# A change to a kernel

A Trainium2 kernel in raw Bass. Each change is traced through the code before it is run; then its result is given, and at the end why.

## The inputs

From the reference program:

~~~python
kernel_name = 'mk_prb_d1_jaxref_r4_306c30'
_drawn_inputs = setup_inputs
def setup_inputs(seed: int=0):
    np.random.seed(seed)
    _w = jnp.asarray
    def _L0_attn_setup():
        import jax, jax.numpy as jnp
        import numpy as np
        import math
        NH, NKV, D = (32, 8, 128)
        def _alibi_slopes(n):
            cp2 = 2 ** math.floor(math.log2(n))
            base = 2.0 ** (-8.0 / cp2)
            slopes = base ** np.arange(1, cp2 + 1, dtype=np.float32)
            if cp2 != n:
                extra_base = 2.0 ** (-4.0 / cp2)
                extra = extra_base ** np.arange(1, 1 + 2 * (n - cp2), 2, dtype=np.float32)
                slopes = np.concatenate([slopes, extra])
            return slopes.astype(np.float32)
        key = jax.random.key(seed)
        k1, k2, k3 = jax.random.split(key, 3)
        B, S, H = (4, 256, 1024)
        qkv_out = NH * D + 2 * NKV * D
        return {'hidden_states': jax.random.normal(k1, (B, S, H), jnp.float32) * 0.02, 'w_qkv': jax.random.normal(k2, (H, qkv_out), jnp.float32) * 0.02, 'w_o': jax.random.normal(k3, (NH * D, H), jnp.float32) * 0.02}
    _L0_attn_in = _L0_attn_setup()
    def _L0_ffn_setup():
        import jax, jax.numpy as jnp
        import numpy as np
        RANKS = (8, 16, 32, 64)
        TOPK = 1
        SCALING = 1.0 / 4
        key = jax.random.key(seed)
        ks = jax.random.split(key, 7)
        D_IN, D_OUT, MAX_R, N_RANKS = (1024, 1024, 64, len(RANKS))
        B_, S_ = (4, 512)
        return {'hidden_states': jax.random.normal(ks[0], (B_, S_, D_IN), jnp.float32), 'W': jax.random.normal(ks[1], (D_OUT, D_IN), jnp.float32) * 0.02, 'b': jax.random.normal(ks[2], (D_OUT,), jnp.float32) * 0.02, 'A': jax.random.normal(ks[3], (MAX_R, D_IN), jnp.float32) * 0.02, 'B': jnp.zeros((D_OUT, MAX_R), jnp.float32) + jax.random.normal(ks[4], (D_OUT, MAX_R), jnp.float32) * 0.02, 'gate_w': jax.random.normal(ks[5], (N_RANKS, D_IN), jnp.float32) * 0.02, 'gate_b': jax.random.normal(ks[6], (N_RANKS,), jnp.float32) * 0.02}
    _L0_ffn_in = _L0_ffn_setup()
    _d = {'L0_attn_hidden_states': _L0_attn_in['hidden_states'], 'L0_attn_w_qkv': _L0_attn_in['w_qkv'], 'L0_attn_w_o': _L0_attn_in['w_o'], 'L0_ffn_W': _L0_ffn_in['W'], 'L0_ffn_b': _L0_ffn_in['b'], 'L0_ffn_A': _L0_ffn_in['A'], 'L0_ffn_B': _L0_ffn_in['B'], 'L0_ffn_gate_w': _L0_ffn_in['gate_w'], 'L0_ffn_gate_b': _L0_ffn_in['gate_b']}
    _x0 = _d['L0_attn_hidden_states']
    _d['L0_attn_hidden_states'] = jax.random.normal(jax.random.fold_in(jax.random.key(seed), 1), (4, 512, 1024), dtype=_x0.dtype)
    del _x0
    return _d
def setup_inputs(seed=0):
    import zlib
    import numpy as np
    out = dict(_drawn_inputs(seed))
    spreads = {}
    factors = {'L0_ffn_b': 3.562, 'L0_ffn_gate_b': 25.518}
    for name, (base, spread) in spreads.items():
        noise = np.random.default_rng([zlib.crc32(name.encode()), seed]).standard_normal(out[name].shape)
        drawn = base * np.exp(spread * noise) if base else spread * noise
        out[name] = jnp.asarray(drawn.astype(out[name].dtype))
    for name, factor in factors.items():
        out[name] = (out[name] * factor).astype(out[name].dtype)
    return out
~~~

## The kernel

This version passes the check below. Parts that the changes do not touch are left out, as marked.

~~~python
from contextlib import ExitStack
import numpy as np
import concourse.bass as bass
from concourse import mybir
ALU = mybir.AluOpType
ACT = mybir.ActivationFunctionType
AX = mybir.AxisListType
F32 = mybir.dt.float32
F32R = mybir.dt.float32r
P = 128
HIDDEN = 1024
HEADS = 32
KV_HEADS = 8
G = HEADS // KV_HEADS
D = 128
BATCH = 4
SEQ = 512
TOKENS = BATCH * SEQ
SCALE = float(D) ** -0.5
EPS = 1e-5
RANKS = (8, 16, 32, 64)
R = max(RANKS)
E = len(RANKS)
MASKED = 1e36
AG = R + E
LK = R + 1
PAIRS = BATCH // 2
TT = 8
KT = 4
QT = SEQ // P
NP = QT * (QT + 1) // 2 * P
# ... lines 32 to 38 stand in the diff
LAST = Q3
TOTAL = PAIRS * MATRICES * STEPS
UNITS = BATCH * HEADS
SETS = UNITS // G
def block_program(nc, x, w_all, w_o, w_ag, w_lora, gate_b, consts, out):
    with ExitStack() as ctx:
        base = 16512
        def at(name, offset, shape, dt=F32):
            return nc.alloc_sbuf_tensor_at(name, shape, dt, offset=base + offset)
        def sem(name):
            return ctx.enter_context(nc.semaphore(name))
        K = 1024
        x_hi = at("x_hi", 0, [P, STEPS, KT, SEQ], F32R)
        x_lo = at("x_lo", 56 * K, [P, STEPS, KT, SEQ], F32R)
        x_raw = at("x_raw", 56 * K, [P, STEPS, KT, SEQ])
        w_hi = at("w_hi", 112 * K, [P, 3, 1024], F32R)
        w_lo = at("w_lo", 124 * K, [P, 3, 1024], F32R)
        raw = [at(f"raw{i}", (136 + 8 * i) * K, [P, KT * 512]) for i in range(4)]
        res_a = at("res_a", 168 * K, [P, 4, 512])
        res_b = at("res_b", 176 * K, [P, 4, 512])
        res_hi = at("res_hi", 184 * K, [P, 4, 512], F32R)
# ... lines 60 to 67 stand in the diff
        ag_rows = at("ag_rows", 192 * K + 6528, [P, 1024])
        ag_out = at("ag_out", 192 * K + 10624, [P, TT, AG])
        u_mask = at("u_mask", 192 * K, [P, TT, R])
        u_hi = at("u_hi", 192 * K + 2176, [P, 1024], F32R)
        u_lo = at("u_lo", 192 * K + 6528, [P, 1024], F32R)
        d_hi = at("d_hi", 192 * K, [P, 512], F32R)
        d_lo = at("d_lo", 192 * K + 10624, [P, 512], F32R)
        rest = 192 * K + 12800
        ident = at("ident", rest, [P, P])
        stats = at("stats", rest + 512, [P, 2, 2, 6])
        moments = at("moments", rest + 640, [P, TT, 2])
        rstd = at("rstd", rest + 704, [P, TT])
        root = at("root", rest + 736, [P, TT])
        newton = at("newton", rest + 768, [P, TT])
        shift = at("shift", rest + 800, [P, TT])
        gbias = at("gbias", rest + 832, [P, E])
        gate_buf = at("gate_buf", rest + 864, [P, 2, TT, E])
        gate_col = at("gate_col", rest + 1120, [P, 10, TT])
# ... lines 86 to 90 left out
        q = at("q", 0, [P, 2, 2, SEQ], F32R)
        k = at("k", 8 * K, [P, 2, 2, SEQ], F32R)
        v = at("v", 16 * K, [P, 2, 2, SEQ], F32R)
        wo_raw = at("wo_raw", 24 * K, [P, 2, HIDDEN])
        dist = at("dist", 32 * K, [P, SEQ])
        bias = at("bias", 34 * K, [P, G, SEQ])
        probs = at("probs", 56 * K, [P, 2, NP])
        pt_hi = at("pt_hi", 66 * K, [P, NP], F32R)
        pt_lo = at("pt_lo", 71 * K, [P, NP], F32R)
        wo_hi = [at(f"wo_hi{i}", (76 + 32 * i) * K, [P, G, HIDDEN], F32R) for i in range(2)]
        wo_lo = [at(f"wo_lo{i}", (92 + 32 * i) * K, [P, G, HIDDEN], F32R) for i in range(2)]
        at_hi = at("at_hi", 140 * K, [P, 2, G, SEQ], F32R)
        at_lo = at("at_lo", 156 * K, [P, 2, G, SEQ], F32R)
        acc = at("acc", 172 * K, [P, TT, HIDDEN])
        qk_s = nc.dram_tensor("qk_s", (BATCH, HEADS + KV_HEADS, P, 2, SEQ), F32).ap()
        v_s = nc.dram_tensor("v_s", (BATCH, KV_HEADS, P, 2, QT, D), F32).ap()
        acc_s = nc.dram_tensor("acc_s", (TOKENS, HIDDEN), F32).ap()
        lora_s = nc.dram_tensor("lora_s", (2, LK, HIDDEN), F32).ap()
        banks = [ctx.enter_context(nc.psum_tensor(f"ps{i}", [P, 512], F32)) for i in range(8)]
        ps_c, ps_b, ps_a, ps_t0, ps_t1, ps_o = banks[0:6]
        fill = banks[6:8]
        score_bank = {3: ps_c[:, :], 2: ps_b[:, 0:3 * P], 0: ps_a[:, 0:P], 1: ps_a[:, P:3 * P]}
# ... lines 113 to 119 stand in the diff
        s_std = sem("s_std")
        s_rstd = sem("s_rstd")
        s_xn = sem("s_xn")
        s_xt = sem("s_xt")
        s_x0_hi = sem("s_x0_hi")
        s_x0_lo = sem("s_x0_lo")
        s_x_raw = sem("s_x_raw")
        s_t1 = sem("s_t1")
# ... lines 128 to 136 left out
        s_bank = sem("s_bank")
# ... lines 138 to 143 left out
        s_store_a = sem("s_store_a")
# ... lines 145 to 151 left out
        s_lora_in = sem("s_lora_in")
# ... lines 153 to 164 left out
        s_u_lo = sem("s_u_lo")
# ... lines 166 to 185 left out
        s_acc_in = [sem(f"s_acc_in{i}") for i in range(TT)]
        s_out = [sem(f"s_out{i}") for i in range(TT)]
        def number(pr, m, st):
            return (pr * MATRICES + m) * STEPS + st
        def place(n):
            return n // (MATRICES * STEPS), n // STEPS % MATRICES, n % STEPS
        def bank_of(n, s):
            return banks[4 * (n % 2) + s]
        def by_act(n):
            _, m, st = place(n)
            return m != FFN and st in (0, 2, 3)
# ... lines 197 to 201 left out
        def sums(pr, m):
            return 4 * (pr * MATRICES + m)
        def plain(pr, m):
            return pr * (MATRICES - 1) + m - (m > FFN)
        def stored_h(pr, m, i):
            return 16 * (4 * plain(pr, m) + i)
        def stored(pr, m, i):
            return 16 * (2 * (pr * MATRICES + m) + i)
        def stores_h(pr, m, i):
            return stored_h(pr, m, i) + 16 * 3 * (4 * pr + (min(i, 4) if m == VALUES else 4))
        def stores_r(pr, m, i):
            return stored(pr, m, i) + 16 * 3 * (2 * pr + (min(i, 2) if m == VALUES else 2))
        WEIGHT = (0, 1, 0, 3, 2, 1, 3)
        SUM = {2: 3, 3: 1, 4: 2, 5: 4}
# ... lines 216 to 225 stand in the diff
            return bank[:, :].rearrange("p (k c) -> p k c", k=KT)
        def unit(n):
            pr, rest_ = n // (2 * HEADS), n % (2 * HEADS)
            g, b, h = rest_ // (2 * G), rest_ // G % 2, rest_ % G
# ... lines 230 to 242 left out
            if n % (2 * G) < G or n >= UNITS - 2 * G:
                return None
            return (n // (2 * G) + 1) * G + n % G
        block = ctx.enter_context(nc.Block())
# ... lines 247 to 262 stand in the diff
                sp.dma_start(raw[i][:, :], w_all[m, i]).then_inc(s_raw[i], 16)
# ... lines 264 to 283 stand in the diff
                        sp.wait_ge(s_w_lo, split(number(pr, m, 2), 1))
# ... lines 285 to 303 stand in the diff
                s = n // G
                if n == 0:
                    sp.wait_ge(s_store_h, stores_h(1, VALUES, 0))
                    sp.wait_ge(s_store_a, stores_r(1, VALUES, 0))
                    sp.wait_ge(s_store_b, stores_r(1, VALUES, 0))
                if n == 2 * HEADS:
                    sp.wait_ge(s_store_h, stores_h(2, VALUES, 0))
                    sp.wait_ge(s_store_a, stores_r(2, VALUES, 0))
                    sp.wait_ge(s_store_b, stores_r(2, VALUES, 0))
                if n >= 2:
                    sp.wait_ge(s_scores, 3 * (n - 1))
                if h == 0:
                    sp.dma_start(k[:, s % 2].bitcast(F32), qk_s[pr * 2 + b, HEADS + g]).then_inc(s_k[s % 2], 16)
                sp.dma_start(q[:, n % 2].bitcast(F32), qk_s[pr * 2 + b, g * G + h]).then_inc(s_q[n % 2], 16)
                if h == 0:
                    if n >= 2 * G:
                        sp.wait_ge(s_o, n - G)
                    sp.dma_start(v[:, s % 2].bitcast(F32),
                                 v_s[pr * 2 + b, g].rearrange("p l t d -> p l (t d)")).then_inc(s_v[s % 2], 16)
                c = chunk_in(n)
                if c is not None:
                    if c == 0:
                        sp.wait_ge(s_bank, 4 * (number(PAIRS - 1, LAST, 3) + 1))
                    if c >= 2:
                        sp.wait_ge(s_wo_lo, c - 1)
                    head = c % HEADS
                    sp.dma_start(wo_raw[:, c % 2, :], w_o[bass.ds(head * P, P), :]).then_inc(s_wo_raw[c % 2], 16)
        @block.gpsimd
        def _(pool):
            pool.dma_start(gbias[:, :], gate_b.partition_broadcast(P)).then_inc(s_const, 16)
            pool.dma_start(slopes[:, :], consts[:, SEQ + P:SEQ + P + HEADS]).then_inc(s_const, 16)
            pool.dma_start(lora_raw[0:LK, :], w_lora).then_inc(s_lora_raw, 16)
            def differences(pr, t):
# ... lines 337 to 339 left out
                pool.wait_ge(s_t1, i + 1)
# ... lines 341 to 343 left out
                if pr and t == 0:
                    pool.wait_ge(s_bank, 4 * number(pr, VALUES, 0))
# ... lines 346 to 349 left out
            def store(m, pr, i, j, level, source, signal):
                b = pr * 2 + j
                if m == VALUES:
                    for t in range(QT):
                        pool.dma_start(v_s[b, 4 * i:4 * i + 4, :, level, t, :].rearrange("g p d -> p g d"),
                                       source[:, t, :].rearrange("p (g d) -> p g d", g=4)).then_inc(signal, 16)
                    return
                first = (HEADS if m == KEYS else 8 * QUERIES[m]) + 4 * i
                pool.dma_start(qk_s[b, first:first + 4, :, level, :].rearrange("h p c -> p h c"),
                               source).then_inc(signal, 16)
            def block_of(dram, pr, i, j):
                b = pr * 2 + j
                return dram[bass.ds(b * SEQ, SEQ), i * 512:(i + 1) * 512].rearrange("(t p) c -> p t c", p=P)
            for pr in range(PAIRS):
                for m in range(MATRICES):
                    lo = 3 * plain(pr, m)
                    if m == VALUES:
# ... lines 367 to 373 left out
                    if m == FFN:
                        pool.wait_ge(s_store_a, stores_r(pr, m, 0))
# ... lines 376 to 379 left out
                        pool.dma_start(lora_hi[0:LK, :].bitcast(F32), lora_s[0]).then_inc(s_lora_in, 16)
                        pool.dma_start(lora_lo[0:LK, :].bitcast(F32), lora_s[1]).then_inc(s_lora_in, 16)
                        pool.wait_ge(s_store_b, stores_r(pr, m, 0))
                        pool.dma_start(res_b[:, :, :], block_of(x, pr, 0, 1)).then_inc(s_before_b, 16)
                        pool.wait_ge(s_drain_v, drained(number(pr, m, 1), 3)[1])
                        pool.dma_start(block_of(acc_s, pr, 0, 0), res_a[:, :, :]).then_inc(s_store_a, 16)
                        pool.wait_ge(s_store_a, stores_r(pr, m, 1))
                        pool.dma_start(res_a[:, :, :], block_of(x, pr, 1, 1)).then_inc(s_before_a, 16)
                        pool.wait_ge(s_drain_v, drained(number(pr, m, 4), 3)[1])
                        pool.dma_start(block_of(acc_s, pr, 1, 1), res_a[:, :, :]).then_inc(s_store_a, 16)
                        pool.wait_ge(s_drain_v, drained(number(pr, m, 5), 3)[1])
                        pool.dma_start(block_of(acc_s, pr, 0, 1), res_b[:, :, :]).then_inc(s_store_b, 16)
                        pool.wait_ge(s_store_b, stores_r(pr, m, 1))
                        pool.dma_start(res_b[:, :, :], block_of(x, pr, 1, 0)).then_inc(s_before_b, 16)
                        pool.wait_ge(s_drain_v, drained(number(pr, m, 6), 3)[1])
                        pool.dma_start(block_of(acc_s, pr, 1, 0), res_b[:, :, :]).then_inc(s_store_b, 16)
                        continue
                    for c, (i, j, res, signal) in enumerate(((0, 0, res_a, s_store_a), (1, 1, res_a, s_store_a),
# ... lines 398 to 401 left out
                        store(m, pr, i, j, 1, res[:, :, :], signal)
                    if m == LAST and pr == PAIRS - 1:
                        pool.wait_ge(s_bank, 4 * (number(pr, m, 4) + 1))
                        pool.dma_start(dist[:, :], consts[:, 0:SEQ]).then_inc(s_const, 16)
                    pool.wait_ge(s_last_hi, 4 * (plain(pr, m) + 1))
                    store(m, pr, 1, 0, 0, res_hi[:, :, :].bitcast(F32), s_store_h)
                    pool.wait_ge(s_drain_v, drained(number(pr, m, 6), 3)[1])
                    store(m, pr, 1, 0, 1, res_b[:, :, :], s_store_b)
                    if m == LAST and pr + 1 < PAIRS:
                        differences(pr + 1, 0)
            pool.wait_ge(s_bank, 4 * TOTAL)
            pool.wait_ge(s_store_h, stores_h(2, VALUES, 0))
            pool.wait_ge(s_store_a, stores_r(2, VALUES, 0))
            pool.wait_ge(s_store_b, stores_r(2, VALUES, 0))
            for tt in range(TT):
                pool.dma_start(acc[:, tt, :], acc_s[bass.ds(tt * P, P), :]).then_inc(s_acc_in[tt], 16)
            for pr in range(PAIRS):
                for b in range(2):
                    last = pr * (SETS // 2) + SETS // 2 - 2 + b
                    for t in range(QT):
                        tt = b * QT + t
                        pool.wait_ge(s_acc, 8 * last + 2 * t + 2)
                        pool.dma_start(out[bass.ds((pr * TT + tt) * P, P), :], acc[:, tt, :]).then_inc(s_out[tt], 16)
                    for t in range(QT):
                        tt = b * QT + t
                        pool.wait_ge(s_out[tt], 16 * (pr + 1))
                        if pr + 1 < PAIRS:
                            pool.dma_start(acc[:, tt, :],
                                           acc_s[bass.ds(((pr + 1) * TT + tt) * P, P), :]).then_inc(s_acc_in[tt], 16)
        @block.tensor
        def _(pe):
# ... lines 433 to 437 left out
            def operand(n, kt, s):
                _, m, st = place(n)
                slot, at_ = (2 * n + kt // 2) % 3, 512 * (kt % 2)
                if m in (VALUES, FFN):
                    mine, whole = slice(s * P, (s + 1) * P), slice(at_, at_ + 512)
                    return ((x_hi[:, st, kt, mine], x_lo[:, st, kt, mine]),
                            (w_hi[:, slot, whole], w_lo[:, slot, whole]))
                mine = slice(at_ + s * P, at_ + (s + 1) * P)
                return ((w_hi[:, slot, mine], w_lo[:, slot, mine]),
                        (x_hi[:, st, kt, :], x_lo[:, st, kt, :]))
# ... lines 448 to 456 left out
                               (lora_hi[0:LK, cols], lora_lo[0:LK, cols]), False, True)
            first_batch, second_batch = [(u_hi[:, j * SEQ:(j + 1) * SEQ], u_lo[:, j * SEQ:(j + 1) * SEQ]) for j in range(2)]
            LORA = {1: (0, first_batch), 4: (1, second_batch), 5: (0, second_batch), 6: (1, (d_hi, d_lo))}
# ... lines 460 to 468 stand in the diff
                for kt in range(KT):
                    if kt % 2 == 0:
                        weights_ready(n, kt // 2)
                        if m == VALUES and st >= 2:
                            pe.wait_ge(s_x_lo, 10 * pr + 2 * (st - 2) + kt // 2 + 1)
                    if kt == 2:
                        between(pr, m, st)
                    for s in range(4):
                        if kt == 0:
                            free(n, s)
                            if m == VALUES and st == 1:
                                pe.wait_ge(s_x1_lo, QT * pr + s + 1)
# ... lines 481 to 486 stand in the diff
                        if kt == KT - 1:
                            last.then_inc(s_bank, 1)
            def turn(pr, t):
                for c, bank in enumerate(turned(pr, t)):
                    j, half = c // 2, c % 2
                    if half == 0:
                        pe.wait_ge(s_xn, 2 * (pr * QT + t) + j + 1)
                    if t == 0 and pr:
                        pe.wait_ge(*drained(number(pr, VALUES, 0) - 2, c))
                    if t == 1 and pr:
                        pe.wait_ge(*drained(number(pr, VALUES, 0) - 1, c))
# ... lines 498 to 507 stand in the diff
                if t == 0:
                    pe.wait_ge(s_t1, pr * QT + 1)
                    pe.wait_ge(s_x_raw, 3 * pr * QT + 3)
                pe.wait_ge(s_x0_lo, pr * QT + t + 1)
                for kt in range(KT):
                    if kt % 2 == 0:
                        weights_ready(n, kt // 2)
                    last = product(bank_of(n, t)[:, :], *operand(n, kt, t), kt == 0, kt == KT - 1)
                    if t == 3 and kt == 1:
                        last.then_inc(s_first, 1)
                last.then_inc(s_bank, 1)
# ... lines 519 to 526 left out
            def between(pr, m, st):
                n = number(pr, m, st)
                one, two, three = (bank_of(n + 1, s) for s in range(3))
                if m == VALUES and st == 6:
# ... lines 531 to 533 left out
                    for to, parts in ((one, ((0, 0), (1, 1))), (two, ((0, 3), (0, 0), (1, 5)))):
                        for half, slot in parts:
                            for kt in range(KT):
                                c = slice((half * KT + kt) * AG, (half * KT + kt + 1) * AG)
                                last = product(to[0:AG, :], (ag_hi[:, c], ag_lo[:, c]),
                                               (x_hi[:, slot, kt, :], x_lo[:, slot, kt, :]),
                                               kt == 0 and (half, slot) == parts[0],
                                               kt == KT - 1 and (half, slot) == parts[-1])
                        last.then_inc(s_ag, 1)
                if m == KEYS and st == 2:
# ... lines 544 to 546 left out
                    for half, to in enumerate((one, two)):
                        for i in range(4):
                            tt = 4 * half + i
                            last = pe.transpose(to[:, i * AG:(i + 1) * AG], ag_rows[0:AG, tt * P:(tt + 1) * P],
                                                ident[0:AG, 0:AG])
                        last.then_inc(s_agt, 1)
                if m == KEYS and st == 6:
# ... lines 554 to 556 left out
                    for half, to in enumerate((one, two)):
                        for i in range(4):
                            last = pe.transpose(to[0:R, i * P:(i + 1) * P], u_mask[:, 4 * half + i, :], ident[:, :])
                    for i in range(4):
                        last = pe.transpose(three[0:R, i * P:(i + 1) * P], d_mask[:, i, :], ident[:, :])
                    last.then_inc(s_ut, 1)
                if m == LAST and st == 6:
                    if pr + 1 < PAIRS:
# ... lines 565 to 567 left out
                            pe.wait_ge(*drained(n - 1, s))
                        scores(0)
            def after_between(pr, m, st):
                if m == KEYS and st == 0:
# ... lines 572 to 578 stand in the diff
                if n % G == 0:
                    pe.wait_ge(s_k[s % 2], 16 * (s // 2 + 1))
                pe.wait_ge(s_q[n % 2], 16 * (n // 2 + 1))
                for c, i in enumerate((3, 2, 0, 1)):
# ... lines 583 to 585 left out
                    last = product(score_bank[i], (q[:, n % 2, 0, cut], q[:, n % 2, 1, cut]),
                                   (k[:, s % 2, 0, keys], k[:, s % 2, 1, keys]), True, True)
                    if i != 0:
                        last.then_inc(s_scores, 1)
            def transposes(n):
                pe.wait_ge(s_probs, n + 1)
                for (to, _, _), blocks in zip(t_banks, (
                        [(0, i) for i in range(4)], [(1, 1), (1, 2), (1, 3), (3, 3)], [(2, 2), (2, 3)])):
                    if to is ps_o and n:
                        pe.wait_ge(s_at_lo, n)
                    for c, (j, i) in enumerate(blocks):
                        last = pe.transpose(to[:, c * P:(c + 1) * P],
                                            probs[:, n % 2, OFF[i] + j * P:OFF[i] + (j + 1) * P], ident[:, :])
                    last.then_inc(s_pt, 1)
            def attend(n):
# ... lines 601 to 604 left out
                for j in (0, 1, 3, 2):
                    width, tile = SEQ - j * P, slice(j * P, (j + 1) * P)
                    last = product(ps_o[:, j * P:SEQ], (v[:, s % 2, 0, tile], v[:, s % 2, 1, tile]),
                                   (pt_hi[:, TOFF[j]:TOFF[j] + width], pt_lo[:, TOFF[j]:TOFF[j] + width]),
                                   j == 0, j == 2)
                last.then_inc(s_o, 1)
            def fill_in(s, tt, half, f):
                pr, g, b, _ = unit(s * G)
# ... lines 613 to 618 left out
                for h in range(G):
                    last = product(fill[f % 2][:, :],
                                   (at_hi[:, s % 2, h, t * P:(t + 1) * P], at_lo[:, s % 2, h, t * P:(t + 1) * P]),
                                   (wo_hi[g % 2][:, h, cols], wo_lo[g % 2][:, h, cols]), h == 0, h == G - 1)
                last.then_inc(s_fill, 1)
            pe.wait_ge(s_ident, 16)
            turn(0, 0)
            for pr in range(PAIRS):
                first_step(pr)
                for m in range(MATRICES):
                    for st in range(1 if m == VALUES else 0, STEPS):
# ... lines 630 to 644 left out
        def _(act):
            def high(to, source, signal):
                nc.scalar.activation(to, source, ACT.Copy).then_inc(signal, 1)
            def weights(n, half):
# ... lines 649 to 652 left out
                if before >= 0:
                    if before % 2:
                        act.wait_ge(s_bank, 4 * (before // 2 + 1))
# ... lines 656 to 663 left out
            def deviation(pr, t):
                act.wait_ge(s_var, pr * QT + t + 1)
                two = slice(2 * t, 2 * t + 2)
                nc.scalar.activation(root[:, two], root[:, two], ACT.Sqrt).then_inc(s_std, 1)
# ... lines 668 to 674 stand in the diff
                i, mine = pr * QT + t, slice(t * P, (t + 1) * P)
                b11, b21, b12, b22 = (in_tiles(bank) for bank in turned(pr, t))
                act.wait_ge(s_xt, 4 * i + 1)
                high(x_hi[:, 0, :, mine], b11, s_x0_hi)
                for c, (slot, source) in enumerate(((4, b12), (5, b22), (1, b21))):
                    act.wait_ge(s_xt, 4 * i + (3, 4, 2)[c])
                    high(x_raw[:, slot, :, mine], source, s_x_raw)
            def second_tile(pr, t):
                i, mine = pr * QT + t, slice(t * P, (t + 1) * P)
                act.wait_ge(s_x_raw, 3 * i + 3)
                high(x_hi[:, 1, :, mine], x_raw[:, 1, :, mine], s_x1_hi)
# ... lines 686 to 696 stand in the diff
                    return
                act.wait_ge(s_t, 3 * QT * (pr + 1))
                high(x_hi[:, st + 1, 2 * half:2 * half + 2, :], x_raw[:, st + 1, 2 * half:2 * half + 2, :], s_x_hi)
            def leave(n):
                pr, m, st = place(n)
                if m == FFN:
                    return
                if st in (0, 2, 3):
                    res = res_b if st == 2 else res_a
                    if st == 2:
                        act.wait_ge(s_store_b, stores_r(pr, m, 0))
                    else:
                        act.wait_ge(s_store_a, stores_r(pr, m, 0 if st == 0 else 1))
                    for s in range(4):
                        act.wait_ge(s_bank, 4 * n + s + 1)
# ... lines 712 to 714 left out
                if st == 6:
                    act.wait_ge(s_store_h, stores_h(pr, m, 3))
                    act.wait_ge(s_res_lo, 3 * plain(pr, m) + 3)
                    for s in range(4):
                        act.wait_ge(s_bank, 4 * n + s + 1)
# ... lines 720 to 724 left out
                if m == VALUES and st == 1 and pr == 0:
# ... lines 726 to 728 left out
            def gate_parts(pr, m, st):
                if m == VALUES and st == 0 and pr == 0:
                    act.wait_ge(s_lora_raw, 16)
                    high(lora_hi[0:LK, :], lora_raw[0:LK, :], s_lora_hi)
                if m == VALUES and st == 3:
                    act.wait_ge(s_ag_raw, 16 * (pr + 1))
                    high(ag_hi[:, :], ag_raw[:, :], s_ag_hi)
                if m == KEYS and st == 4:
                    act.wait_ge(s_gate, pr + 1)
                    nc.scalar.activation(gate_buf[:, 1], gate_buf[:, 1], ACT.Exp).then_inc(s_gate_exp, 1)
            def gate_ends(pr, m, st):
                if m == KEYS and st == 6:
                    act.wait_ge(s_ut, pr + 1)
                    n = number(pr, m, st)
                    for s, to in enumerate((u_hi[0:R, 0:512], u_hi[0:R, 512:1024], d_hi[0:R, :])):
                        high(to, bank_of(n + 1, s)[0:R, :], s_u_hi)
            def ahead(pr, m, st):
                if m == LAST and pr + 1 < PAIRS:
                    if st == 4:
                        deviation(pr + 1, 0)
# ... lines 749 to 757 stand in the diff
            def transposed(n):
                for i, (ps, to, width) in enumerate(t_banks):
                    act.wait_ge(s_pt, 3 * n + i + 1)
                    high(pt_hi[:, to:to + width], ps[:, 0:width], s_pt_hi)
# ... lines 762 to 773 left out
                act.wait_ge(s_wo_raw[c % 2], 16 * (c // 2 + 1))
                if c % G == 0 and c >= 2 * G:
                    act.wait_ge(s_fill, 16 * (c // G - 1))
                high(wo_hi[c // G % 2][:, c % G, :], wo_raw[:, c % 2, :], s_wo_hi)
# ... lines 778 to 787 stand in the diff
                    for st in range(STEPS):
                        n = number(pr, m, st)
                        weights(n + 1, 0)
                        later_operand(pr, m, st, 0)
# ... lines 792 to 798 left out
                leave(number(pr, MATRICES - 1, STEPS - 1))
            for n in range(UNITS + 2):
# ... lines 801 to 806 left out
                if n < UNITS:
# ... lines 808 to 810 left out
                    if chunk_in(n) is not None:
                        out_weights(chunk_in(n))
        @block.vector
        def _(dve):
# ... lines 815 to 819 left out
            def low(to, source, high, signal):
                nc.vector.tensor_tensor(to, source, high.bitcast(F32), ALU.subtract).then_inc(signal, 1)
            def weights(n, half):
                if n >= TOTAL:
                    return
                dve.wait_ge(s_w_hi, split(n, half))
                low(w_lo[:, (2 * n + half) % 3, :], raw[WEIGHT[place(n)[2]]][:, half * 1024:(half + 1) * 1024],
# ... lines 827 to 836 stand in the diff
                link(last)
                two = slice(2 * t, 2 * t + 2)
                nc.vector.tensor_scalar(root[:, two], moments[:, two, 1], EPS, None, ALU.add).then_inc(s_var, 1)
            def reciprocals(pr, t):
                i = pr * QT + t
                two = slice(2 * t, 2 * t + 2)
                mean, variance = moments[:, two, 0], moments[:, two, 1]
                dve.wait_ge(s_std, i + 1)
                link(nc.vector.reciprocal(rstd[:, two], root[:, two]))
                link(nc.vector.scalar_tensor_tensor(newton[:, two], variance, EPS, rstd[:, two], ALU.add, ALU.mult))
                link(nc.vector.scalar_tensor_tensor(newton[:, two], newton[:, two], -0.5, rstd[:, two], ALU.mult, ALU.mult))
                link(nc.vector.scalar_tensor_tensor(rstd[:, two], newton[:, two], 1.5, rstd[:, two], ALU.add, ALU.mult))
                nc.vector.scalar_tensor_tensor(shift[:, two], mean, -1.0, rstd[:, two], ALU.mult,
                                               ALU.mult).then_inc(s_rstd, 1)
            def turned_tile(pr, t):
                i, mine = pr * QT + t, slice(t * P, (t + 1) * P)
                b11 = in_tiles(turned(pr, t)[0])
                dve.wait_ge(s_x_raw, 3 * i + 1)
                nc.vector.tensor_tensor(x_raw[:, 3, :, mine], x_raw[:, 4, :, mine], b11, ALU.subtract).then_inc(s_t1, 1)
                dve.wait_ge(s_x0_hi, i + 1)
                low(x_lo[:, 0, :, mine], b11, x_hi[:, 0, :, mine], s_x0_lo)
            def second_tile(pr, t):
                i, mine = pr * QT + t, slice(t * P, (t + 1) * P)
                dve.wait_ge(s_x1_hi, i + 1)
                dve.wait_ge(s_t, 3 * i + 3)
                low(x_lo[:, 1, :, mine], x_raw[:, 1, :, mine], x_hi[:, 1, :, mine], s_x1_lo)
# ... lines 863 to 873 stand in the diff
                    return
                dve.wait_ge(s_x_hi, 10 * pr + 2 * (st - 1) + half + 1)
                part = slice(2 * half, 2 * half + 2)
                low(x_lo[:, st + 1, part, :], x_raw[:, st + 1, part, :], x_hi[:, st + 1, part, :], s_x_lo)
            def weight_sums(pr, m, st):
                a11, a12, a21, a22 = (r[:, :] for r in raw)
                g = pr * MATRICES + m
                if st == 0:
# ... lines 882 to 886 left out
                    dve.wait_ge(s_w_lo, split(number(pr, m, 0), 1))
                    dve.wait_ge(s_sum, sums(pr, m) + 2)
                    nc.vector.tensor_tensor(a11, a22, a11, ALU.subtract).then_inc(s_sum, 1)
                if st == 1:
                    dve.wait_ge(s_w_lo, split(number(pr, m, 1), 1))
                    dve.wait_ge(s_sum, sums(pr, m) + 3)
                    nc.vector.tensor_tensor(a12, a12, a11, ALU.subtract).then_inc(s_sum, 1)
            def add(res, n, s):
                dve.wait_ge(s_bank, 4 * n + s + 1)
                nc.vector.tensor_tensor(res[:, s, :], bank_of(n, s)[:, :], res[:, s, :], ALU.add).then_inc(s_drain_v, 1)
            def leave(n):
                pr, m, st = place(n)
                if m == FFN:
# ... lines 900 to 914 left out
                if st == 6:
                    dve.wait_ge(s_store_b, stores_r(pr, m, 1))
# ... lines 917 to 919 left out
            def results(n):
                pr, m, st = place(n)
                if m == FFN or st not in (1, 4, 5):
# ... lines 923 to 926 left out
            def gate_ends(pr, m, st):
                n = number(pr, m, st)
                if m == VALUES and st == 6:
                    for half in range(2):
                        dve.wait_ge(s_ag, 2 * pr + half + 1)
                        nc.vector.tensor_copy(ag_rows[0:AG, half * SEQ:(half + 1) * SEQ],
                                              bank_of(n + 1, half)[0:AG, :]).then_inc(s_ag_row, 1)
                if m == KEYS and st == 2:
# ... lines 935 to 939 left out
                if m == KEYS and st == 6:
                    for s, (to, hi) in enumerate(((u_lo[0:R, 0:512], u_hi[0:R, 0:512]),
# ... lines 942 to 944 left out
                        low(to, bank_of(n + 1, s)[0:R, :], hi, s_u_lo)
            def gate_parts(pr, m, st):
                if m == VALUES and st == 0 and pr == 0:
                    dve.wait_ge(s_lora_hi, 1)
                    low(lora_lo[0:LK, :], lora_raw[0:LK, :], lora_hi[0:LK, :], s_lora_lo)
                if m == VALUES and st == 3:
                    dve.wait_ge(s_ag_hi, pr + 1)
                    low(ag_lo[:, :], ag_raw[:, :], ag_hi[:, :], s_ag_lo)
                if m == KEYS and st == 3:
# ... lines 954 to 956 left out
                if m == KEYS and st == 4:
                    gate_weights(pr)
                if m == KEYS and st == 5:
# ... lines 960 to 962 left out
                if m == KEYS and st == 6:
                    nc.vector.memset(d_hi[R:LK, :].bitcast(F32), 0.0)
                    nc.vector.memset(d_lo[R:LK, :].bitcast(F32), 0.0)
            def ahead(pr, m, st):
                if m == LAST and pr + 1 < PAIRS:
                    if st == 4:
                        deviation(pr + 1, 0)
# ... lines 970 to 978 stand in the diff
                        bias_of(0, h)
                    maxima(0)
            def gate_scores():
                z, d = gate_buf[:, 0], gate_buf[:, 1]
                link(nc.vector.tensor_tensor(z, ag_out[:, :, R:AG],
                                             gbias[:, :].unsqueeze(1).to_broadcast([P, TT, E]), ALU.add))
                link(nc.vector.tensor_reduce(gate_col[:, 0], z, AX.X, ALU.max))
                nc.vector.tensor_tensor(d, z, gate_col[:, 0].unsqueeze(2).to_broadcast([P, TT, E]),
                                        ALU.subtract).then_inc(s_gate, 1)
            def gate_weights(pr):
# ... lines 989 to 993 left out
                link(nc.vector.tensor_tensor(p, e, inv.unsqueeze(2).to_broadcast([P, TT, E]), ALU.mult))
# ... lines 995 to 998 left out
            def gate_masks():
                top, rtop, weight, p01, p012, *chosen = (gate_col[:, i] for i in range(2, 10))
                link(nc.vector.tensor_tensor(weight, top, rtop, ALU.mult))
                for to, before in zip(chosen, (gate_buf[:, 0, :, 0], p01, p012)):
                    last = nc.vector.tensor_tensor(to, before, top, ALU.is_lt)
                link(last)
                for to in chosen:
                    last = nc.vector.tensor_tensor(to, to, weight, ALU.mult)
                link(last)
                lows = (0,) + RANKS[:-1]
                for low_rank, rank, w in zip(lows, RANKS, [weight] + chosen):
                    last = nc.vector.tensor_tensor(
                        u_mask[:, :, low_rank:rank], ag_out[:, :, low_rank:rank],
                        w.unsqueeze(2).to_broadcast([P, TT, rank - low_rank]), ALU.mult)
                link(last)
                nc.vector.tensor_tensor(d_mask[:, :, :], u_mask[:, 0:QT, :], u_mask[:, QT:TT, :],
# ... lines 1015 to 1018 left out
            def maxima(n):
# ... lines 1020 to 1023 left out
                for c, i in enumerate((3, 2, 0, 1)):
                    if i != 1:
                        dve.wait_ge(s_scores, 3 * n + c + 1)
                    nc.vector.tensor_tensor_reduce(
                        out=probs[:, n % 2, OFF[i]:OFF[i] + (i + 1) * P], in0=score_bank[i],
                        in1=bias[:, h, SEQ - (i + 1) * P:SEQ], scale=-SCALE, scalar=3e38,
                        op0=ALU.add, op1=ALU.min, accum_out=neg_max[:, i:i + 1]).then_inc(s_neg_max, 1)
                if b == 1 and (pr, g) != (PAIRS - 1, KV_HEADS - 1):
                    dve.wait_ge(s_neg_max, QT * (n + 1))
                    bias_of((g + 1) % KV_HEADS, h)
            def normalise(n):
# ... lines 1035 to 1037 left out
                for i in range(QT):
                    tile = probs[:, n % 2, OFF[i]:OFF[i] + (i + 1) * P]
                    last = nc.vector.tensor_scalar(tile, tile, row_inv[:, i:i + 1], None, ALU.mult)
                last.then_inc(s_probs, 1)
# ... lines 1042 to 1055 left out
                nc.vector.tensor_tensor(to, fill[f % 2][:, :], to, ALU.add).then_inc(s_acc, 1)
            def out_weights(c):
                dve.wait_ge(s_wo_hi, c + 1)
                low(wo_lo[c // G % 2][:, c % G, :], wo_raw[:, c % 2, :], wo_hi[c // G % 2][:, c % G, :], s_wo_lo)
# ... lines 1060 to 1069 stand in the diff
                    for st in range(STEPS):
                        n = number(pr, m, st)
                        weights(n + 1, 0)
                        later_operand(pr, m, st, 0)
# ... lines 1074 to 1086 left out
                leave(number(pr, MATRICES - 1, STEPS - 1))
            for n in range(UNITS + G + 1):
# ... lines 1089 to 1097 left out
                if n < UNITS:
                    normalise(n)
                    if chunk_in(n) is not None:
# ... lines 1101 to 1103 left out
def constants():
    row = np.arange(P)[:, None]
    rel = row - (np.arange(SEQ)[None, :] - (SEQ - P))
    dist = np.where(rel >= 0, np.sqrt(np.maximum(rel, 0).astype(np.float32)), np.float32(MASKED))
    slopes = np.float32(2.0 ** (-8.0 / HEADS)) ** np.arange(1, HEADS + 1, dtype=np.float32)
    rows = np.broadcast_to(-slopes.astype(np.float64) / SCALE, (P, HEADS))
    return np.concatenate([dist, np.eye(P), rows], axis=1).astype(np.float32)
def blocks(matrix):
    return matrix.reshape(2, KT, P, 2, 512).transpose(3, 0, 2, 1, 4).reshape(4, P, KT * 512)
def kernel(L0_attn_hidden_states, L0_attn_w_qkv, L0_attn_w_o, L0_ffn_W, L0_ffn_b, L0_ffn_A, L0_ffn_B,
# ... lines 1114 to 1118 left out
    w_qkv = np.asarray(L0_attn_w_qkv).reshape(HIDDEN, -1, HIDDEN)
    matrices = {VALUES: w_qkv[:, 5], KEYS: w_qkv[:, 4], FFN: np.asarray(L0_ffn_W).T,
                Q0: w_qkv[:, 0], Q1: w_qkv[:, 1], Q2: w_qkv[:, 2], Q3: w_qkv[:, 3]}
    ag = np.concatenate([np.asarray(L0_ffn_A), np.asarray(L0_ffn_gate_w)]).T
    arrays = {
        "x": f(np.asarray(L0_attn_hidden_states).reshape(TOKENS, HIDDEN)),
        "w_all": f(np.stack([blocks(matrices[m]) for m in range(MATRICES)])),
# ... lines 1126 to 1133 left out
    out = nc.dram_tensor("out", (TOKENS, HIDDEN), F32, kind="ExternalOutput").ap()
# ... lines 1135 to 1137 left out
~~~

## The check

Each version is built for the chip and then run in the instruction-level simulator with its race detector on. The run must end, and the outputs must be finite and agree with the reference within bounds. A version can fail by a data race, a semaphore race, a deadlock, NaN or inf, wrong values, a read of memory that it has not written, or a refusal by the build. The simulator fills memory that was never written with NaN and refuses most reads of bytes that still belong to an earlier tile.

## Change 1, to the kernel above

~~~diff
--- before.py
+++ after.py
@@ -32,7 +32,7 @@
 OFF = [P * (i * (i + 1) // 2) for i in range(QT)]
 TOFF = {0: 0, 1: 512, 3: 896, 2: 1024}
 MATRICES = 7
-VALUES, KEYS, Q0, FFN, Q1, Q2, Q3 = range(MATRICES)
+VALUES, KEYS, FFN, Q0, Q1, Q2, Q3 = range(MATRICES)
 QUERIES = {Q0: 0, Q1: 1, Q2: 2, Q3: 3}
 STEPS = 7
 STARTS = (0, 1, 3)
@@ -60,8 +60,7 @@
         lora_hi = at("lora_hi", 184 * K, [P, HIDDEN], F32R)
         lora_lo = at("lora_lo", 188 * K, [P, HIDDEN], F32R)
         lora_raw = at("lora_raw", 176 * K, [P, HIDDEN])
-        rows_a = at("rows_a", 192 * K, [P, 3, HIDDEN])
-        rows_b = at("rows_b", 168 * K, [P, 2, HIDDEN])
+        rows = at("rows", 16 * K, [P, TT, HIDDEN])
         ag_raw = at("ag_raw", 192 * K, [P, 8 * AG])
         ag_hi = at("ag_hi", 192 * K + 2176, [P, 8 * AG], F32R)
         ag_lo = at("ag_lo", 192 * K + 4352, [P, 8 * AG], F32R)
@@ -113,7 +112,7 @@
         t_banks = [(ps_t0, 0, 512), (ps_t1, 512, 512), (ps_o, 1024, 256)]
         s_ident = sem("s_ident")
         s_const = sem("s_const")
-        s_rows = [sem(f"s_rows{i}") for i in range(5)]
+        s_rows = [sem(f"s_rows{i}") for i in range(TT)]
         s_raw = [sem(f"s_raw{i}") for i in range(4)]
         s_link = sem("s_link")
         s_var = sem("s_var")
@@ -216,10 +215,6 @@
         def loaded(pr, m, st):
             g = pr * MATRICES + m
             return 16 * ((2 * g + 2) if st == 6 else (2 * g + 1) if WEIGHT[st] == 3 else g + 1)
-        def row_tile(pr, i):
-            slot = i if i < 5 else i - 5
-            buffer = rows_a[:, slot, :] if slot < 3 else rows_b[:, slot - 3, :]
-            return buffer, (s_rows[slot], 16 * ((2 * pr if slot < 3 else pr) + 1 + (i >= 5)))
         def turned(pr, t):
             return [bank_of(number(pr, VALUES, 0 if t == 0 else 1), c) for c in range(4)]
         def in_tiles(bank):
@@ -247,16 +242,12 @@
         @block.sync
         def _(sp):
             sp.dma_start(ident[:, :], consts[:, SEQ:SEQ + P]).then_inc(s_ident, 16)
-            def tokens(pr, i):
-                t, j = i // 2, i % 2
-                if i >= 5:
-                    sp.wait_ge(s_xt, 2 * (pr * TT + i - 4))
-                elif pr and i < 3:
-                    sp.wait_ge(s_bank, 4 * number(pr - 1, FFN, 6) + 4)
-                elif pr:
-                    sp.wait_ge(s_store_a, stores_r(pr - 1, LAST, 2))
-                buffer, (signal, _) = row_tile(pr, i)
-                sp.dma_start(buffer, x[bass.ds((pr * 2 + j) * SEQ + t * P, P), :]).then_inc(signal, 16)
+            def tokens(pr, t):
+                if pr:
+                    sp.wait_ge(s_bank, 4 * (number(pr - 1, LAST, t + 2) + 1))
+                for j in range(2):
+                    sp.dma_start(rows[:, 2 * t + j, :],
+                                 x[bass.ds((pr * 2 + j) * SEQ + t * P, P), :]).then_inc(s_rows[2 * t + j], 16)
             def weights(pr, m, i, st):
                 if st is not None:
                     sp.wait_ge(s_w_lo, split(number(pr, m, 0) + st, 1))
@@ -264,20 +255,15 @@
             tokens(0, 0)
             tokens(0, 1)
             weights(0, 0, 0, None)
-            for i in range(2, 5):
-                tokens(0, i)
+            tokens(0, 2)
+            tokens(0, 3)
             for i in range(1, 4):
                 weights(0, 0, i, None)
-            for i in range(5, TT):
-                tokens(0, i)
             for pr in range(PAIRS):
                 for m in range(MATRICES):
                     if m == VALUES:
                         sp.wait_ge(s_xt, 2 * TT * (pr + 1))
                         sp.dma_start(ag_raw[:, :], w_ag).then_inc(s_ag_raw, 16)
-                    if m == LAST and pr + 1 < PAIRS:
-                        for i in range(3):
-                            tokens(pr + 1, i)
                     follow = None if pr == PAIRS - 1 and m == MATRICES - 1 else (m + 1) % MATRICES
                     if follow is not None:
                         sp.wait_ge(s_sum, sums(pr, m) + 4)
@@ -285,19 +271,21 @@
                         sp.dma_start(raw[0][:, :], w_all[follow, 0]).then_inc(s_raw[0], 16)
                     sp.wait_ge(s_w_lo, split(number(pr, m, 3), 1))
                     sp.dma_start(raw[3][:, :], w_all[m, 3]).then_inc(s_raw[3], 16)
+                    if m == LAST and follow is not None:
+                        tokens(pr + 1, 0)
                     if follow is not None:
                         sp.wait_ge(s_w_lo, split(number(pr, m, 4), 1))
                         sp.dma_start(raw[2][:, :], w_all[follow, 2]).then_inc(s_raw[2], 16)
+                        if m == LAST:
+                            tokens(pr + 1, 1)
                         sp.wait_ge(s_w_lo, split(number(pr, m, 5), 1))
                         sp.dma_start(raw[1][:, :], w_all[follow, 1]).then_inc(s_raw[1], 16)
                         if m == LAST:
-                            tokens(pr + 1, 3)
-                            tokens(pr + 1, 4)
+                            tokens(pr + 1, 2)
                         sp.wait_ge(s_w_lo, split(number(pr, m, 6), 1))
                         sp.dma_start(raw[3][:, :], w_all[follow, 3]).then_inc(s_raw[3], 16)
                         if m == LAST:
-                            for i in range(5, TT):
-                                tokens(pr + 1, i)
+                            tokens(pr + 1, 3)
             sp.wait_ge(s_bank, 4 * (number(PAIRS - 1, LAST, 2) + 1))
             for n in range(UNITS):
                 pr, g, b, h = unit(n)
@@ -460,9 +448,6 @@
             def step(pr, m, st):
                 n = number(pr, m, st)
                 extra = LORA.get(st) if m == FFN else None
-                if m == FFN and st == 1:
-                    pe.wait_ge(s_u_lo, 3 * (pr + 1))
-                    pe.wait_ge(s_lora_in, 32 * (pr + 1))
                 if m == VALUES and st == 1:
                     pe.wait_ge(s_t1, QT * (pr + 1))
                     pe.wait_ge(s_x_raw, 3 * QT * (pr + 1))
@@ -481,6 +466,9 @@
                         last = product(bank_of(n, s)[:, :], *operand(n, kt, s),
                                        kt == 0 and st in STARTS, kt == KT - 1 and extra is None)
                         if kt == KT - 1 and extra is not None:
+                            if st == 1 and s == 0:
+                                pe.wait_ge(s_u_lo, 3 * (pr + 1))
+                                pe.wait_ge(s_lora_in, 32 * (pr + 1))
                             last = lora(bank_of(n, s), s, *extra)
                         if kt == 1 and s == 3:
                             last.then_inc(s_first, 1)
@@ -498,10 +486,10 @@
                     if t >= 2:
                         pe.wait_ge(s_t1, pr * QT + t)
                         pe.wait_ge(s_x_raw, 3 * (pr * QT + t))
-                    tile = row_tile(pr, 2 * t + j)[0]
                     for kt in range(KT):
                         ht = KT * half + kt
-                        last = pe.transpose(bank[:, kt * P:(kt + 1) * P], tile[:, ht * P:(ht + 1) * P], ident[:, :])
+                        last = pe.transpose(bank[:, kt * P:(kt + 1) * P],
+                                            rows[:, 2 * t + j, ht * P:(ht + 1) * P], ident[:, :])
                     last.then_inc(s_xt, 1)
             def first_tile(pr, t):
                 n = number(pr, VALUES, 0)
@@ -572,7 +560,7 @@
                     pe.wait_ge(s_ag_row, 2 * pr + 2)
                 if m == KEYS and st == 3:
                     pe.wait_ge(s_ag_out, 2 * (pr + 1))
-                if m == Q0 and st == 0:
+                if m == FFN and st == 0:
                     pe.wait_ge(s_u_lo, 3 * (pr + 1))
             def scores(n):
                 s = n // G
@@ -668,7 +656,7 @@
             def normalised(pr, t):
                 act.wait_ge(s_rstd, pr * QT + t + 1)
                 for j in range(2):
-                    tile = row_tile(pr, 2 * t + j)[0]
+                    tile = rows[:, 2 * t + j, :]
                     nc.scalar.activation(tile, tile, ACT.Identity, bias=shift[:, 2 * t + j:2 * t + j + 1],
                                          scale=rstd[:, 2 * t + j:2 * t + j + 1]).then_inc(s_xn, 1)
             def turned_tile(pr, t):
@@ -686,11 +674,10 @@
             def operands(pr):
                 for t in range(1, QT):
                     turned_tile(pr, t)
-                    if t + 1 < QT:
-                        deviation(pr, t + 1)
                     second_tile(pr, t - 1)
-                    if t + 1 < QT:
-                        normalised(pr, t + 1)
+                    if t + 2 < QT:
+                        deviation(pr, t + 2)
+                        normalised(pr, t + 2)
                 second_tile(pr, QT - 1)
             def later_operand(pr, m, st, half):
                 if m != VALUES or st not in range(1, STEPS - 1):
@@ -749,9 +736,11 @@
                         normalised(pr + 1, 0)
                     if st == 5:
                         deviation(pr + 1, 1)
+                        normalised(pr + 1, 1)
                     if st == 6:
                         turned_tile(pr + 1, 0)
-                        normalised(pr + 1, 1)
+                        deviation(pr + 1, 2)
+                        normalised(pr + 1, 2)
                 if m == LAST and pr + 1 == PAIRS and st == 6:
                     for c in range(QT):
                         exponential(0, c)
@@ -778,10 +767,12 @@
             deviation(0, 0)
             normalised(0, 0)
             deviation(0, 1)
+            turned_tile(0, 0)
+            normalised(0, 1)
             weights(0, 0)
             weights(0, 1)
-            turned_tile(0, 0)
-            normalised(0, 1)
+            deviation(0, 2)
+            normalised(0, 2)
             for pr in range(PAIRS):
                 operands(pr)
                 for m in range(MATRICES):
@@ -827,10 +818,10 @@
                     w_hi[:, (2 * n + half) % 3, :], s_w_lo)
             def deviation(pr, t):
                 for j in range(2):
-                    tile, landed = row_tile(pr, 2 * t + j)
-                    dve.wait_ge(*landed)
+                    dve.wait_ge(s_rows[2 * t + j], 16 * (pr + 1))
                     for half in range(2):
-                        last = nc.vector.bn_stats(stats[:, j, half, :], tile[:, half * 512:(half + 1) * 512])
+                        last = nc.vector.bn_stats(stats[:, j, half, :],
+                                                  rows[:, 2 * t + j, half * 512:(half + 1) * 512])
                 link(last)
                 for j in range(2):
                     last = nc.vector.bn_aggr(moments[:, 2 * t + j, :], stats[:, j])
@@ -863,11 +854,10 @@
             def operands(pr):
                 for t in range(1, QT):
                     turned_tile(pr, t)
-                    if t + 1 < QT:
-                        deviation(pr, t + 1)
                     second_tile(pr, t - 1)
-                    if t + 1 < QT:
-                        reciprocals(pr, t + 1)
+                    if t + 2 < QT:
+                        deviation(pr, t + 2)
+                        reciprocals(pr, t + 2)
                 second_tile(pr, QT - 1)
             def later_operand(pr, m, st, half):
                 if m != VALUES or st not in range(1, STEPS - 1):
@@ -970,9 +960,11 @@
                         reciprocals(pr + 1, 0)
                     if st == 5:
                         deviation(pr + 1, 1)
+                        reciprocals(pr + 1, 1)
                     if st == 6:
                         turned_tile(pr + 1, 0)
-                        reciprocals(pr + 1, 1)
+                        deviation(pr + 1, 2)
+                        reciprocals(pr + 1, 2)
                 if m == LAST and pr + 1 == PAIRS and st == 6:
                     dve.wait_ge(s_const, 48)
                     for h in range(G):
@@ -1060,10 +1052,12 @@
             deviation(0, 0)
             reciprocals(0, 0)
             deviation(0, 1)
+            reciprocals(0, 1)
+            turned_tile(0, 0)
             weights(0, 0)
             weights(0, 1)
-            turned_tile(0, 0)
-            reciprocals(0, 1)
+            deviation(0, 2)
+            reciprocals(0, 2)
             for pr in range(PAIRS):
                 operands(pr)
                 for m in range(MATRICES):
~~~

### Trace

**1. Hunks in order.**
- `VALUES, KEYS, FFN, Q0, ...`: FFN becomes matrix 2 and Q0 matrix 3.
- `rows` at 16K, [P, 8, 1024], replaces `rows_a` (192K) and `rows_b` (168K). `s_rows` goes from 5 to 8 and `row_tile` goes.
- SP `tokens(pr, t)` loads two rows per tile under a new `s_bank` wait. Its call places move.
- PE: the FFN step-1 waits on `s_u_lo` and `s_lora_in` move to just before the first `lora` product. `turn` reads `rows`. The `after_between` guard moves from Q0 to FFN.
- ACT and DVE: `normalised` and `deviation` use `rows`. `operands`, `ahead` and the startup are reordered so that tile 2 is prepared ahead.

**2. Bytes of `rows`.** The size is 8 * 4096 = 32 KiB, so it spans 16K to 48K. `x_hi` has seven slots of 8 KiB from 0. Tile t therefore covers slot t+2: tile 0 is 16K–24K (slot 2), and tile 3 is 40K–48K (slot 5). Slots 0 and 1, which `turned_tile` and `second_tile` write, end at 16K. `x_raw` and `x_lo` start at 56K. Of the `x_hi` slots, only 2 to 5 share bytes with `rows`.

**3. Is the load for pair 1 ordered after the reads of `x_hi`?** `tokens(1, t)` waits `s_bank >= 4 * (number(0, LAST, t + 2) + 1)`. For t=0 that is number 44, value 180. For t=3 it is number 47, value 192. `operand` reads `x_hi[:, st]`, so slot t+2 is last read in step t+2 of LAST. The increments sit on the matmuls, which the Trainium skill says complete in program order. The DVE `low` that reads these slots, and the ACT `high` that fills them, belong to VALUES and precede PE through `s_x_lo`. The AG products over slots 0, 3, 1 and 5 are also in VALUES. The waited value covers every earlier user.

**4. Does ACT overwrite `rows` too early with `x_hi`?** The first such write is `later_operand` at VALUES st=1, `x_hi[:, 2]`. It follows `operands(pr)` on ACT, whose `turned_tile(pr, 3)` waits `s_xt` at 4i+1, 4i+3, 4i+4 and 4i+2. With i=3 the largest is 16, the last transpose of the pair, and pair 1 gives 32. All reads of `rows` by PE are over. The DVE statistics and the in-place ACT writes precede those transposes through `s_rstd` and `s_xn`. This closes on `act.wait_ge(s_xt, 4 * i + (3, 4, 2)[c])`.

**5. First contents and counts.** Each `s_rows[i]` gets one 16 per pair, and DVE waits `16 * (pr + 1)` before `bn_stats`. Pair 0 loads all four tiles before the loop; pair 1 loads 0 to 3 in LAST. The next load into a row follows the consumed previous one, so no two DMAs share a semaphore in flight. The new operands are SBUF F32, as before.

**6. Prepared-tile order.** Pair 0: ACT does deviation 0, normalised 0, deviation 1, turned 0, normalised 1, weights, deviation 2, normalised 2. DVE does deviation and reciprocals 0, then 1, turned 0, weights, and 2. ACT's normalised 1 needs `s_rstd >= 2`; DVE supplies it after `s_std >= 2`, which ACT has issued before turned 0. DVE's turned 0 needs `s_x_raw >= 1` and `s_x0_hi >= 1`, from ACT's turned 0. ACT there needs only PE's `turn(0, 0)`, fed by normalised 0. In `operands`, t=1 handles tile 3; at t=2 and t=3 `t + 2 < QT` is false. Every tile is prepared once, before `turned_tile` uses it. `stats` is reused by consecutive deviations, but `link(last)` and the strict queue separate them; `moments`, `root` and `newton` have per-tile columns.

**7. Can the LAST matrix of pair 0 lock?** SP issues `raw[3]` for step 6 before `tokens(1, 0)`, which needs only LAST step 2. Tile 1 needs `s_w_lo` of step 4 and bank step 3, tile 2 step 5 and bank step 4, tile 3 step 6 and bank step 5. DVE asks for tile 0 at st 4, tile 1 at st 5, tile 2 at st 6 and tile 3 in `operands(1)`. By then DVE has issued `weights(n + 1)` for step 6 during st 5, before `ahead` if the loop holds its printed start; the rest of that loop is left out. The new meeting of DVE and ACT at st 5 (reciprocals 1) repeats the shape of st 4. `leave(LAST, 6)` sits after the matrix loop and is not needed by tile 2. No cycle appears in printed lines.

**8. FFN straight after KEYS: PSUM.** `between(KEYS, 6)` transposes the masks into the banks of n+1, now FFN step 0. ACT and DVE read them, ending with `s_u_lo`. The moved guard `m == FFN and st == 0` waits `3 * (pr + 1)`, before FFN step 0 writes them. It moves with the step that owns those banks.

**9. Moved waits in FFN step 1.** The loop is kt outer, s inner. At kt=3, s=0, the waits run before the first `lora`, so `s_first` at kt=1 still fires. ACT and DVE weights for step 2 need that increment and receive it. `s_lora_in` comes from pool once KEYS has been stored. KEYS step 6 drains in the iteration after it, depending on `s_bank` of KEYS and not on `lora`. No cycle.

**10. Does `lora_hi` collide with `res_hi`?** Both are at 184K. Pool's load follows waits in lines 376 to 379, which are left out. With FFN=2, `plain(pr, FFN)` is 6pr+2, the count of KEYS finished, so `stores_h(pr, FFN, 0)` would be right if used there; that is not seen. After FFN, Q0's `res_hi` writes follow a Q0 `s_bank`, and PE is then past FFN step 6.

**11. Is the constant row of `d_hi` ready?** The memset of `d_hi[R:LK]` is a DVE instruction of KEYS st 6. The operand is first read at FFN step 6. Even if it trails `s_u_lo`, PE first waits for step 6 weights, whose `s_w_lo` DVE issues afterwards.

**12. Counts and data by name.** `plain(Q0)` is now 6pr+2 and stays continuous. `stored` counts all seven matrices, with two `res_a` and two `res_b` stores each. `matrices[m]` is stacked by name, and query heads use `QUERIES[m]`. `ag_raw` at 192K for pair 1 waits `s_xt >= 32`, after the FFN reads of `u_*` and `d_*` on PE.

**13. Weighing.** The riskiest new access is the DMA into `rows` over live `x_hi` slots. The `s_bank` wait on step t+2 closes it before the load, and the `s_xt` waits close it before the refill. What remains is in left-out lines that may depend on the order of FFN and Q0, or on the place of `ahead`. The printed lines point to a clean run, so the forecast is a pass.

Verdict before the run: it passes the check (chance of passing: 86 in 100).

### Result

The version failed with a data race.

~~~text
PsumBankConflict: PSUM bank conflict (core 0): PE WRITE(ps4) and the earlier DVE READ(ps4) both use PSUM bank 4, partitions 0-31, and nothing orders them: the earlier instruction is DVE instruction #42 and engine PE is only synchronized with DVE instructions through #41.
Prior Instruction I-19238 : DVE TensorTensor wait:S[s_x0_hi]>=2 out=[dt.float32r@x_lo_50_set+128:[[14336, 128], [512, 4], [1, 128]]] in=[dt.float32@ps4_set:[[512, 128], [1, 512]], dt.float32@x_hi_49_set+128:[[14336, 128], [512, 4], [1, 128]]] op=AluOpType.subtract  update:S[s_x0_lo]++1
Current Instruction I-1239 :  PE Matmult wait:S[s_x_raw]>=6 out=[dt.float32@ps4_set:[[512, 128], [1, 128]]] in=[dt.float32@ident_75_set:[[128, 128], [1, 128]], dt.float32@rows_64_set+4096:[[8192, 128], [1, 128]]] start_tensor_calc=True stop_tensor_calc=True is_transpose=True tile_size=(128, 128) tile_position=(0, 0) 
~~~

## Trying a fix

The message sets the PE transpose of `rows` from element 4096, row 4, against a DVE read of `ps4`. Row 4 is tile 2, j=0, so the write is `turn(0, 2)`. The DVE instruction, waiting `s_x0_hi>=2`, is the `low` into `x_lo[:, 0]` at the end of `turned_tile(0, 1)`. `turned` gives tiles 1 to 3 the same four banks. PE waits `s_t1>=2` and `s_x_raw>=6`, which cover the earlier DVE subtraction and the ACT reads, but not this `low`. Before the change, `reciprocals(0, 2)` followed it, so `s_xn` covered it through `s_rstd`. The moved `reciprocals(pr, 2)` calls break that order in both pairs; `reciprocals(pr, 3)` now also precedes `turned_tile(pr, 2)`. The repair must order `turn(pr, t)` after `s_x0_lo` of tile t-1 for t=2 and 3. A wait there keeps the early preparation.

~~~diff
--- before.py
+++ after.py
@@ -486,4 +486,5 @@
                     if t >= 2:
                         pe.wait_ge(s_t1, pr * QT + t)
+                        pe.wait_ge(s_x0_lo, pr * QT + t)
                         pe.wait_ge(s_x_raw, 3 * (pr * QT + t))
                     for kt in range(KT):
~~~

Each `turned_tile` adds one to `s_x0_lo`, so `pr * QT + t` means that tile t-1 has been read from its bank, in both pairs. That `low` needs only the transposes and ACT copies of its own tile, never the next turn, so the wait closes no cycle. No space or count changes. The remaining risk is a second fault behind this one, in the new order of FFN or in the loads of `rows`, likely in left-out lines. Chance of passing: 82 in 100.

The patched version passed the check.

The pass confirms that the new wait orders `turn` for tiles 2 and 3 after the DVE reads of the tile before, and that no second fault stopped the check; the patched version was not run on a chip. It cures the fault and keeps the early preparation. It gives up only the overlap of those transposes with the preceding `low`. The `s_t1` wait beside it is now implied, since DVE raises `s_t1` first.

## Why change 1 failed

Two engines on one PSUM bank and quadrant must be ordered, reads against writes included: the message applies this rule, and the Trainium skill's PSUM page states it. A semaphore raised by the first of two reads says nothing of the second.

Before the change, DVE's in-order queue and the chain `s_rstd`, `normalised`, `s_xn` carried that order to PE without a wait of its own. A run on a chip can go wrong: an overlap raises `PSUM_COLLISION` with wrong data, and a late DVE reads tile 2's values. How often that happens was not measured.

The trace in hindsight. Step 6 fell short. It followed `s_rstd`, `s_std` and `s_x_raw` only as producers and concluded "Every tile is prepared once, before `turned_tile` uses it", which is true but is not enough. It never asked which wait frees the PSUM banks that `turn` refills. The guard `pe.wait_ge(s_t1, pr * QT + t)` was printed as context, and `turned_tile` prints two DVE reads of `b11`, with `s_t1` on the first. Comparing the old place of `reciprocals` with the new one would have shown what `s_xn` had carried.

Step 8 did examine PSUM reuse, but only for the mask transposes of KEYS and FFN. Step 13 consequently ranked the `rows` DMA as the riskiest access and placed what remained in left-out lines, although the guard, both reads of `b11` and the moved `reciprocals` were all printed. The `s_bank` arithmetic of step 3 (44 gives 180, 47 gives 192) is right and unaffected by the result.

To carry over. When a change moves work earlier on one engine's queue, list what its completion semaphore implied about the instructions formerly ahead of it. For each buffer refilled downstream, a PSUM bank or any other, check that the remaining waits cover the last access of each other engine, not only its first.
